# A change to a kernel

A Trainium2 kernel in Tile. Each change is traced through the code before it is run; then its result is given, and at the end why.

## The inputs

From the reference program:

~~~python
kernel_name = 'mk_macaron_d1_jaxref_r4_0ed17a'
~~~

The reference program's inputs, by name, type and shape:

~~~text
L0_attn_x: float32 [4, 1024, 512]
L0_attn_W_in: float32 [2048, 512]
L0_attn_conv_w: float32 [1024, 4]
L0_attn_conv_b: float32 [1024]
L0_attn_Wx: float32 [160, 1024]
L0_attn_dt_ln_w: float32 [128]
L0_attn_b_ln_w: float32 [16]
L0_attn_c_ln_w: float32 [16]
L0_attn_Wdt: float32 [1024, 128]
L0_attn_dt_bias: float32 [1024]
L0_attn_A: float32 [1024, 16]
L0_attn_D: float32 [1024]
L0_attn_Wout: float32 [512, 1024]
L0_ffn_gate_w: float32 [1408, 512]
L0_ffn_up_w: float32 [1408, 512]
L0_ffn_down_w: float32 [512, 1408]
L0_ffn_gate_s: float32 [1408]
L0_ffn_up_s: float32 [1408]
L0_ffn_down_s: float32 [512]
~~~

## The kernel

This version passes the check below.

~~~python
from contextlib import ExitStack
import concourse.bass as bass
import concourse.tile as tile
from concourse import mybir
from concourse.masks import make_identity
from concourse._compat import with_exitstack
F32 = mybir.dt.float32
AF = mybir.ActivationFunctionType
ALU = mybir.AluOpType
PSUM = bass.MemoryType.PSUM
P = 128
B, L, H = 4, 1024, 512
I, N, K, R = 1024, 16, 4, 128
INTER = 1408
EPS = 1e-5
KH = H // P
NI = I // P
NF = INTER // P
T = 256
J = T // P
CPB = L // T
NCS = B * CPB
Q = 32
S = P // Q
NS = N // S
BC = 2 * N
RO = R + BC
HEAD = 10
LEAD = 13
BEGUN = 7
THREE = (1, 3, 5, 8, 10, 12)
RING = 15
@with_exitstack
def macaron_kernel(ctx: ExitStack, tc: tile.TileContext, a: dict, out: bass.AP):
    nc = tc.nc
    const = ctx.enter_context(tc.tile_pool(name="const", bufs=1))
    small = ctx.enter_context(tc.tile_pool(name="small", bufs=4))
    p1 = ctx.enter_context(tc.tile_pool(name="p1", bufs=1))
    p2 = ctx.enter_context(tc.tile_pool(name="p2", bufs=2))
    p3 = ctx.enter_context(tc.tile_pool(name="p3", bufs=3))
    p4 = ctx.enter_context(tc.tile_pool(name="p4", bufs=4))
    p8 = ctx.enter_context(tc.tile_pool(name="p8", bufs=8))
    ring = ctx.enter_context(tc.tile_pool(name="ring", bufs=RING))
    dram = ctx.enter_context(tc.tile_pool(name="scratch", bufs=1, space=bass.MemoryType.DRAM))
    dram4 = ctx.enter_context(tc.tile_pool(name="scratch4", bufs=4, space=bass.MemoryType.DRAM))
    ps_a = ctx.enter_context(tc.tile_pool(name="ps_a", bufs=4, space=PSUM))
    ps_y = ctx.enter_context(tc.tile_pool(name="ps_y", bufs=1, space=PSUM))
    ps_m = ctx.enter_context(tc.tile_pool(name="ps_m", bufs=3, space=PSUM))
    yps = ps_y.tile([P, 2, T], F32, name="yps")
    ident = const.tile([P, P], F32, name="ident")
    make_identity(nc, ident)
    neg_half = const.tile([P, 4], F32, name="neg_half")
    nc.gpsimd.memset(neg_half, -0.5)
    fold = const.tile([P, Q], F32, name="fold")
    nc.vector.tensor_tensor(fold, ident[:, 0:Q], ident[:, Q : 2 * Q], ALU.add)
    for s in range(2, S):
        nc.vector.tensor_tensor(fold, fold, ident[:, s * Q : (s + 1) * Q], ALU.add)
    gate_s = const.tile([P, NF], F32, name="gate_s")
    up_s = const.tile([P, NF], F32, name="up_s")
    conv_w = const.tile([P, NI, K], F32, name="conv_w")
    conv_b = const.tile([P, NI], F32, name="conv_b")
    dt_b = const.tile([P, NI], F32, name="dt_b")
    d_w = const.tile([P, NI], F32, name="d_w")
    a_w = const.tile([P, NI * S, NS], F32, name="a_w")
    ln_w = const.tile([P, RO], F32, name="ln_w")
    ds2 = const.tile([P, H], F32, name="ds2")
    w_x = const.tile([P, NI, RO], F32, name="w_x")
    w_dt = const.tile([P, I], F32, name="w_dt")
    state = const.tile([P, NI * S, NS], F32, name="state")
    g_all = const.tile([P, NI, T], F32, name="g")
    back = const.tile([P, KH, K - 1], F32, name="back")
    def load_small():
        nc.scalar.dma_start(out=gate_s, in_=a["gate_s"])
        nc.scalar.dma_start(out=up_s, in_=a["up_s"])
        for t, n in ((conv_w, "conv_w"), (conv_b, "conv_b"), (dt_b, "dt_bias"), (d_w, "D"), (a_w, "A")):
            nc.scalar.dma_start(out=t, in_=a[n])
        for o, n, m in ((0, "dt_ln_w", R), (R, "b_ln_w", N), (R + N, "c_ln_w", N)):
            nc.scalar.dma_start(out=ln_w[:, o : o + m], in_=a[n].partition_broadcast(P))
        nc.scalar.dma_start(out=ds2, in_=a["down_s"].partition_broadcast(P))
        nc.vector.tensor_scalar(ds2, ds2, 0.5, None, ALU.mult)
    def load(**kw):
        return tc.keep_in_program_order(nc.sync.dma_start(**kw))
    def load_resident():
        load(out=w_x, in_=a["Wx"].rearrange("(k p) o -> p k o", p=P))
        load(out=w_dt, in_=a["Wdt"])
    class Work:
        def __init__(self, cost, vector, emit, blocks=(), until=None, settled=False):
            self.cost, self.vector, self.emit, self.settled = cost, vector, emit, settled
            self.blocks, self.until = blocks, until or self
    queue = []
    given, held = {}, {}
    def fetch():
        while queue and sum(map(len, held.values())) < LEAD:
            w = queue[0]
            got = given.setdefault(id(w), [])
            name, it = w.blocks[len(got)]
            t = ring.tile([P, H], F32, tag="w", name=f"w_{name}")
            load(out=t, in_=a[name][it])
            got.append(t)
            held.setdefault(id(w.until), []).append(t)
            if len(got) == len(w.blocks):
                queue.pop(0)
    stores = []
    def store(out, in_):
        stores.append([0, out, in_])
    def write(age=0):
        while stores and stores[0][0] >= age:
            _, out, in_ = stores.pop(0)
            load(out=out, in_=in_)
    pin = tc.keep_in_program_order
    deferred = []
    def defer(parts, emit):
        deferred.append([parts, emit])
    def passed(entries):
        for e in entries:
            e[0] -= 1
        while deferred and deferred[0][0] <= 0:
            deferred.pop(0)[1]()
    def settle():
        while deferred:
            deferred.pop(0)[1]()
    def do(w):
        if w.settled:
            settle()
        before = list(deferred) if w.cost else []
        if w.blocks:
            got = given.pop(id(w))
            assert len(got) == len(w.blocks)
            w.emit(got)
        else:
            w.emit()
        passed(before)
        held.pop(id(w), None)
        fetch()
        for x in stores:
            x[0] += 1
        write(2)
    NOTHING = Work(0, 0, lambda: None)
    def then(f, *args):
        return Work(0, 0, lambda: f(*args))
    def cols(t):
        return t.rearrange("p (k o) -> p k o", k=KH)
    x1 = [dram.tile([P, H], F32, name=f"x1_{r}") for r in range(B * L // P)]
    x2 = [dram.tile([P, H], F32, name=f"x2_{r}") for r in range(B * L // P)]
    def stats(src, name):
        stt = small.tile([P, nc.vector.BN_STATS_DIM], F32, tag="st", name=f"st{name}")
        mv = small.tile([P, nc.vector.BN_AGGR_DIM], F32, tag="mv", name=f"mv{name}")
        ve = small.tile([P, 1], F32, tag="ve", name=f"ve{name}")
        rs = small.tile([P, 1], F32, tag="rs", name=f"rs{name}")
        nb = small.tile([P, 1], F32, tag="nb", name=f"nb{name}")
        nc.vector.bn_stats(stt, src)
        nc.vector.bn_aggr(mv, stt)
        xn = p3.tile([P, H], F32, tag="xn", name=f"xn{name}")
        def roots():
            pin(nc.gpsimd.tensor_scalar(ve, mv[:, 1:2], EPS, None, ALU.add))
            pin(nc.gpsimd.tensor_tensor(rs, ve, neg_half[:, 0:1], ALU.pow))
            pin(nc.gpsimd.tensor_scalar(nb, mv[:, 0:1], rs, -1.0, ALU.mult, ALU.mult))
        left = [roots, lambda: pin(nc.scalar.activation(xn, src, AF.Identity, bias=nb, scale=rs))]
        def more():
            if left:
                left.pop(0)()
                defer(1, more)
        defer(1, more)
        return xn, left
    def flip(cell, dst, name, more=lambda: None):
        xn, left = cell
        while left:
            left.pop(0)()
        tp = ps_m.tile([P, KH, P], F32, tag="mm", name=f"tp{name}")
        for k in range(KH):
            nc.tensor.transpose(tp[:, k, :], xn[:, k * P : (k + 1) * P], ident)
        def out_of():
            pin(nc.scalar.copy(dst, tp))
            more()
        defer(1, out_of)
    class FFN:
        def __init__(self, name, tiles):
            self.name, self.tiles = name, tiles
            self.n = len(tiles) * P
            self.x = {}
        def load(self):
            if any(stage == 2 for stage, _ in self.tiles):
                settle()
                write()
            for t, (stage, r) in enumerate(self.tiles):
                if t in self.x:
                    continue
                x = self.x[t] = p8.tile([P, H], F32, tag="xf", name=f"xf{self.name}_{t}")
                load(out=x, in_=a["x"][r * P : (r + 1) * P, :] if stage == 1 else x2[r])
        def stats(self, t):
            return stats(self.x[t], f"f{self.name}_{t}")
        def flip(self, xn, t):
            if not hasattr(self, "xT"):
                self.xT = p1.tile([P, KH, 2 * T], F32, tag="fxT", name=f"fxT{self.name}")
            flip(xn, self.xT[:, :, t * P : (t + 1) * P], f"f{self.name}_{t}")
        def product(self, name, it, t):
            o = ps_m.tile([P, 2 * T], F32, tag="mm", name=f"{name}{self.name}_{it}")
            w = cols(t)
            for k in range(KH):
                nc.tensor.matmul(
                    o[:, : self.n], lhsT=w[:, k, :], rhs=self.xT[:, k, : self.n],
                    start=(k == 0), stop=(k == KH - 1),
                )
            return o[:, : self.n]
        def gate(self):
            self.done = 0
            def part(it):
                def emit(w):
                    if it == 0:
                        self.hd = p1.tile([P, NF, 2 * T], F32, tag="hd", name=f"hd{self.name}")
                    gp = self.product("gate_w", it, w[0])
                    nc.scalar.activation(
                        self.hd[:, it, : self.n], gp, AF.Copy, scale=gate_s[:, it : it + 1]
                    )
                    if it % 4 == 3 or it == NF - 1:
                        h = self.hd[:, self.done : it + 1, : self.n]
                        nc.scalar.activation(h, h, AF.Silu)
                        self.done = it + 1
                return Work(KH * self.n, 0, emit, [("gate_w", it)], settled=it == 0)
            return [part(it) for it in range(NF)]
        def up(self):
            def part(it):
                def emit(w):
                    up = self.product("up_w", it, w[0])
                    h = self.hd[:, it, : self.n]
                    nc.vector.scalar_tensor_tensor(h, up, up_s[:, it : it + 1], h, ALU.mult, ALU.mult)
                return Work(KH * self.n, self.n, emit, [("up_w", it)])
            return [part(it) for it in range(NF)]
        def down(self):
            wd = []
            def part(t):
                def emit(w=None):
                    wd.extend(w or [])
                    nm = f"{self.name}_{t}"
                    op = ps_m.tile([P, H], F32, tag="mm", name=f"fo{nm}")
                    for it in range(NF):
                        nc.tensor.matmul(
                            op, lhsT=self.hd[:, it, t * P : (t + 1) * P], rhs=wd[it],
                            start=(it == 0), stop=(it == NF - 1),
                        )
                    x = self.x[t]
                    tmp = p2.tile([P, H], F32, tag="tmp", name=f"tmp{nm}")
                    stage, r = self.tiles[t]
                    def scaled():
                        pin(nc.vector.tensor_tensor(tmp, op, ds2, ALU.mult))
                        defer(1, added)
                    def added():
                        pin(nc.gpsimd.tensor_tensor(x, x, tmp, ALU.add))
                        store(x1[r] if stage == 1 else out[r * P : (r + 1) * P, :], x)
                    defer(1, scaled)
                return Work(NF * H, H, emit, [("down_w", it) for it in range(NF)] if t == 0 else ())
            r = [part(t) for t in range(len(self.tiles))]
            r[0].until, r[0].settled = r[-1], True
            return r
    st = {k: {} for k in range(NCS)}
    def prep_load(k):
        settle()
        write()
        for j in range(J):
            x = st[k]["xi", j] = p4.tile([P, H], F32, tag="xi", name=f"xi{k}_{j}")
            load(out=x, in_=x1[k * J + j])
    def prep_stats(k, j):
        return stats(st[k]["xi", j], f"m{k}_{j}")
    def prep_flip(k, j, xn):
        if j == 0:
            st[k]["xnT"] = p1.tile([P, KH, K - 1 + T], F32, tag="xnT", name=f"mxT{k}")
        xnT = st[k]["xnT"]
        def edges():
            if j == 0 and k % CPB == 0:
                pin(nc.gpsimd.memset(xnT[:, :, 0 : K - 1], 0.0))
            elif j == 0:
                pin(nc.gpsimd.tensor_copy(xnT[:, :, 0 : K - 1], back))
            if j == J - 1:
                pin(nc.gpsimd.tensor_copy(back, xnT[:, :, T : T + K - 1]))
        o = K - 1 + j * P
        flip(xn, xnT[:, :, o : o + P], f"m{k}_{j}", edges)
    def prep_conv(k):
        def part(i):
            def emit(w):
                if i == 0:
                    st[k]["u"] = p2.tile([P, NI, T], F32, tag="u", name=f"u{k}")
                u = st[k]["u"]
                hp = ps_m.tile([P, 512], F32, tag="mm", name=f"hp{k}_{i}")
                w = cols(w[0])
                for kk in range(KH):
                    nc.tensor.matmul(
                        hp[:, : K - 1 + T], lhsT=w[:, kk, :], rhs=st[k]["xnT"][:, kk, :],
                        start=(kk == 0), stop=(kk == KH - 1),
                    )
                nc.scalar.activation(
                    u[:, i, :], hp[:, 0:T], AF.Identity,
                    bias=conv_b[:, i : i + 1], scale=conv_w[:, i, 0:1],
                )
                def taps():
                    for q in range(1, K):
                        pin(nc.vector.scalar_tensor_tensor(
                            u[:, i, :], hp[:, q : q + T], conv_w[:, i, q : q + 1], u[:, i, :],
                            ALU.mult, ALU.add,
                        ))
                    if i == NI - 1:
                        defer(1, lambda: pin(nc.scalar.activation(u, u, AF.Silu)))
                defer(1, taps)
            return Work(KH * T, 4 * T, emit, [("W_in", i)], settled=i == 0)
        return [part(i) for i in range(NI)]
    def prep_params(k):
        d = st[k]
        sn = [None] * J
        parts = ((0, R), (R, N), (R + N, N))
        def product(j):
            def emit():
                if j == 0:
                    d["sp"] = ps_m.tile([P, J, T], F32, tag="mm", name=f"sp{k}")
                sp = d["sp"]
                for i in range(NI):
                    nc.tensor.matmul(
                        sp[:, j, :RO], lhsT=d["u"][:, i, j * P : (j + 1) * P], rhs=w_x[:, i, :],
                        start=(i == 0), stop=(i == NI - 1),
                    )
                if j == J - 1:
                    scaled(sp)
            return Work(NI * RO, H, emit, settled=j == 0)
        def scaled(sp):
            todo = []
            for j in range(J):
                nm = f"{k}_{j}"
                sq = p1.tile([P, RO], F32, tag="sq", name=f"sq{nm}")
                ss = small.tile([P, 3], F32, tag="ss", name=f"ss{nm}")
                rr = small.tile([P, 3], F32, tag="rr", name=f"rr{nm}")
                sn[j] = p2.tile([P, RO], F32, tag="sn", name=f"sn{nm}")
                for q, (o, m) in enumerate(parts):
                    nc.scalar.activation(
                        sq[:, o : o + m], sp[:, j, o : o + m], AF.Square, accum_out=ss[:, q : q + 1]
                    )
                nc.gpsimd.tensor_scalar(ss[:, 0:1], ss[:, 0:1], 1.0 / R, EPS, ALU.mult, ALU.add)
                nc.gpsimd.tensor_scalar(ss[:, 1:3], ss[:, 1:3], 1.0 / N, EPS, ALU.mult, ALU.add)
                nc.gpsimd.tensor_tensor(rr, ss, neg_half[:, 0:3], ALU.pow)
                todo.append((j, rr))
            def weigh():
                for j, rr in todo:
                    for q, (o, m) in enumerate(parts):
                        pin(nc.vector.scalar_tensor_tensor(
                            sn[j][:, o : o + m], sp[:, j, o : o + m], rr[:, q : q + 1],
                            ln_w[:, o : o + m], ALU.mult, ALU.mult,
                        ))
            defer(1, weigh)
        def turn():
            tsT = d["tsT"] = p1.tile([P, T], F32, tag="tsT", name=f"tsT{k}")
            bcT = p1.tile([BC, T], F32, tag="bcT", name=f"bcT{k}")
            t1 = ps_m.tile([P, 2, T], F32, tag="mm", name=f"t1{k}")
            for j in range(J):
                c = slice(j * P, (j + 1) * P)
                nc.tensor.transpose(t1[:, 0, c], sn[j][:, 0:R], ident)
                nc.tensor.transpose(t1[0:BC, 1, c], sn[j][:, R:RO], ident)
            nc.vector.tensor_copy(tsT, t1[:, 0, :])
            nc.vector.tensor_copy(bcT, t1[0:BC, 1, :])
            row = dram4.tile([BC // S, S, T], F32, tag="bcd", name=f"bcd{k}")
            load(out=row.rearrange("g s t -> (g s) t"), in_=bcT)
            bc = d["bc"] = p2.tile([P, BC // S, T], F32, tag="bc", name=f"bc{k}")
            for s in range(S):
                load(
                    out=bc[s * Q : (s + 1) * Q],
                    in_=row[:, s, :].unsqueeze(0).to_broadcast([Q, BC // S, T]),
                )
            d["ready"] = True
        return [product(j) for j in range(J)] + [NOTHING, Work(2 * J * P, H, turn, settled=True)]
    def head(k, i):
        d = st[k]
        nm = f"{k}_{i}"
        dp = ps_m.tile([P, 2, T], F32, tag="mm", name=f"dp{nm}")
        z = p1.tile([P, 2, T], F32, tag="z", name=f"z{nm}")
        e = p1.tile([P, 2, T], F32, tag="e", name=f"e{nm}")
        lg = p1.tile([P, 2, T], F32, tag="lg", name=f"lg{nm}")
        dd = p2.tile([P, 2, 2, T], F32, tag="dd", name=f"dd{nm}")
        de = dd[:, :, 0, :]
        def products():
            for q in range(2):
                nc.tensor.matmul(
                    dp[:, q, :], lhsT=w_dt[:, (i + q) * P : (i + q + 1) * P], rhs=d["tsT"],
                    start=True, stop=True,
                )
        def split():
            for q in range(2):
                b = dt_b[:, i + q : i + q + 1]
                pin(nc.scalar.activation(z[:, q, :], dp[:, q, :], AF.Abs, bias=b))
                pin(nc.scalar.activation(dd[:, q, 0, :], dp[:, q, :], AF.Relu, bias=b))
        def logs():
            pin(nc.scalar.activation(z, z, AF.Exp, scale=-1.0))
            pin(nc.scalar.activation(lg, z, AF.Ln, bias=1.0))
        def correct():
            pin(nc.gpsimd.tensor_tensor(e, e, z, ALU.subtract))
            pin(nc.gpsimd.tensor_tensor(lg, lg, e, ALU.subtract))
        def complete():
            pin(nc.gpsimd.tensor_tensor(de, de, lg, ALU.add))
            pin(nc.gpsimd.tensor_tensor(dd[:, :, 1, :], de, d["u"][:, i : i + 2, :], ALU.mult))
            d["dd", i] = dd[:, 0]
            d["dd", i + 1] = dd[:, 1]
        return [
            products,
            split,
            logs,
            lambda: pin(nc.gpsimd.tensor_scalar(e, z, 1.0, 1.0, ALU.add, ALU.subtract)),
            correct,
            complete,
        ]
    def rows(k, i):
        row = st[k]["row", i] = dram4.tile([S, Q, 2 * T], F32, tag="row", name=f"row{k}_{i}")
        load(out=row.rearrange("j p t -> (j p) t"), in_=st[k]["dd", i].rearrange("p a t -> p (a t)"))
    def spread(k, i):
        rep = st[k]["rep", i] = p2.tile([P, S, 2, T], F32, tag="rep", name=f"rep{k}_{i}")
        for s in range(S):
            load(
                out=rep[s * Q : (s + 1) * Q].rearrange("p j a t -> p j (a t)"),
                in_=st[k]["row", i].rearrange("j p t -> p j t"),
            )
    def gate(k):
        def part(i):
            def emit(w):
                assert k == 0 or ("gated", i) in st[k - 1]
                gp = ps_m.tile([P, 512], F32, tag="mm", name=f"gp{k}_{i}")
                w = cols(w[0])
                for kk in range(KH):
                    nc.tensor.matmul(
                        gp[:, :T], lhsT=w[:, kk, :], rhs=st[k]["xnT"][:, kk, K - 1 :],
                        start=(kk == 0), stop=(kk == KH - 1),
                    )
                nc.scalar.copy(g_all[:, i, :], gp[:, :T])
                if i == NI - 1:
                    nc.scalar.activation(g_all, g_all, AF.Silu)
            return Work(KH * T, 0, emit, [("W_in", NI + i)])
        return [part(i) for i in range(NI)]
    def unit(k, i, g):
        d = st[k]
        rep = d["rep", i]
        first, last = k % CPB == 0, k % CPB == CPB - 1
        nm = f"{k}_{i}_{g}"
        b0 = i * S
        if g == 0:
            d["yp"] = yps[:, i % 2, :]
        yp = d["yp"]
        pr = p3.tile([P, S, T], F32, tag="pr", name=f"pr{nm}")
        for h in range(0, S, 2):
            hs = slice(h, h + 2)
            da = ps_a.tile([P, 2, T], F32, tag="da", name=f"da{nm}_{h}")
            sb = p4.tile([P, 2, T], F32, tag="sb", name=f"sb{nm}_{h}")
            for j in range(2):
                nc.scalar.activation(
                    da[:, j, :], rep[:, h + j, 0, :], AF.Exp, scale=a_w[:, b0 + h + j, g : g + 1]
                )
            nc.gpsimd.tensor_tensor(
                sb, rep[:, hs, 1, :], d["bc"][:, g : g + 1, :].to_broadcast([P, 2, T]), ALU.mult
            )
            for j in range(2):
                nc.vector.tensor_tensor_scan(
                    da[:, j, :], da[:, j, :], sb[:, j, :],
                    0.0 if first else state[:, b0 + h + j, g : g + 1], ALU.mult, ALU.add,
                )
            if not last:
                nc.scalar.copy(state[:, b0 + h : b0 + h + 2, g : g + 1], da[:, :, T - 1 : T])
            if chores:
                chores.pop(0)()
            nc.vector.tensor_tensor(
                pr[:, hs, :], da, d["bc"][:, NS + g : NS + g + 1, :].to_broadcast([P, 2, T]), ALU.mult
            )
        summed.append((k, i, g, yp, pr))
    summed = []
    def add_up():
        k, i, g, yp, pr = summed.pop(0)
        for j in range(S):
            nc.tensor.matmul(
                yp[j * Q : (j + 1) * Q, :], lhsT=fold, rhs=pr[:, j, :],
                start=(g == 0), stop=(g == NS - 1),
            )
        if g == NS - 1:
            u = st[k]["u"][:, i, :]
            nc.vector.scalar_tensor_tensor(u, u, d_w[:, i : i + 1], yp, ALU.mult, ALU.add)
    def gated(k, i):
        u = st[k]["u"][:, i, :]
        pin(nc.gpsimd.tensor_tensor(u, u, g_all[:, i, :], ALU.mult))
        st[k]["gated", i] = True
    def tail_load(k):
        for j in range(J):
            x = st[k]["xo", j] = p4.tile([P, H], F32, tag="xi", name=f"xo{k}_{j}")
            load(out=x, in_=x1[k * J + j])
    def tail(k):
        wo = []
        def part(j):
            def emit(w=None):
                wo.extend(w or [])
                assert all(("gated", i) in st[k] for i in range(NI))
                x = st[k]["xo", j]
                op = ps_m.tile([P, H], F32, tag="mm", name=f"op{k}_{j}")
                for i in range(NI):
                    nc.tensor.matmul(
                        op, lhsT=st[k]["u"][:, i, j * P : (j + 1) * P], rhs=wo[i],
                        start=(i == 0), stop=(i == NI - 1),
                    )
                nc.vector.tensor_tensor(x, x, op, ALU.add)
                if k + 1 < NCS:
                    store(x2[k * J + j], x)
            return Work(NI * H, H, emit, [("Wout", i) for i in range(NI)] if j == 0 else (), settled=j == 0)
        r = [part(j) for j in range(J)]
        r[0].until = r[-1]
        return r
    def weave(xs, by):
        r = []
        for n, w in enumerate(xs):
            r.append(w)
            r += by[n : n + 1]
        return r, by[len(xs) :]
    def flips(f, prep):
        seq = [(f, t) for t in range(len(f.tiles))] if f else []
        if prep is not None:
            seq += [(None, j) for j in range(J)]
        xn = {}
        def begin(n):
            if n < len(seq):
                of, t = seq[n]
                xn[n] = of.stats(t) if of else prep_stats(prep, t)
        def start():
            begin(0)
            begin(1)
        def part(n):
            def emit():
                of, t = seq[n]
                if of:
                    of.flip(xn[n], t)
                else:
                    prep_flip(prep, t, xn[n])
                begin(n + 2)
            return Work(KH * P, H if n + 2 < len(seq) else 0, emit)
        return [Work(0, 2 * H, start)] + [part(n) for n in range(len(seq))]
    first = [(1, r) for r in range(J, NCS * J)]
    second = [(2, r) for r in range((NCS - 1) * J)]
    beside = {}
    for k in range(NCS):
        m = 3 if k in THREE else 4
        ones = min(len(first), 4 if k == 0 else 3 if k == 1 else 2)
        twos = m - ones
        beside[k] = [first.pop(0) for _ in range(ones)] + [second.pop(0) for _ in range(twos)]
        done_1 = NCS * J - len(first)
        assert done_1 >= min(NCS, k + 3) * J
        assert all(r < (k - 1) * J for stage, r in beside[k] if stage == 2)
    last = second + [(2, r) for r in range((NCS - 1) * J, NCS * J)]
    ffn = {k: FFN(k, beside[k]) for k in range(NCS)}
    def end_load():
        for j in range(J):
            end.x[len(end.tiles) - J + j] = st[NCS - 1]["xo", j]
        end.load()
    def background(k):
        f = ffn[k]
        if k == 0:
            down, turn, params = f.down(), flips(None, 1), prep_params(1)
            ready[k] = params[-1]
            return (
                weave(gate_0[BEGUN:] + f.up(), gate(0))[0] + down[:J]
                + [then(prep_load, 1), turn[0]] + weave(down[J:], turn[1:])[0] + [then(ffn[1].load)]
                + weave(prep_conv(1), flips(ffn[1], None))[0] + [NOTHING] + params
            )
        prep = k + 1 if k + 1 < NCS else None
        gates, out_of = gate(k), tail(k - 1)
        turn = flips(None, prep) if prep is not None else []
        conv = params = []
        if prep is not None:
            conv, params = prep_conv(prep), prep_params(prep)
            ready[k] = params[-1]
        parts = [then(tail_load, k - 1)]
        if prep is not None:
            parts.append(then(prep_load, k + 1))
        parts += turn[:1]
        p = [NOTHING] * 4 + gates + turn[1:] + out_of + conv
        tiles = f.gate() + f.up()
        p = [p[n : n + 2] for n in range(0, len(p), 2)]
        p += [[NOTHING]] * 4 + [[w] for w in params]
        turn = flips(ffn[k + 1], None) if k + 1 < NCS else []
        for n, w in enumerate(tiles):
            parts.append(w)
            for q in p[n : n + 1]:
                parts += q
            if n == len(tiles) - NF and k + 1 < NCS:
                parts.append(then(ffn[k + 1].load))
            if n == len(tiles) - NF and k + 1 == NCS:
                parts.append(then(tail_load, k))
                parts.append(then(end_load))
            if n == len(tiles) - 2:
                parts += turn[:1]
        w, turn = weave(turn[1:2] + f.down(), [NOTHING] + turn[2:])
        return parts + w + turn
    ready = {}
    start = FFN("p", [(1, r) for r in range(J)])
    down, gate_0 = start.down(), ffn[0].gate()
    turn_f, turn_m = flips(ffn[0], None), flips(None, 0)
    front = flips(start, None) + start.gate() + [then(load_resident)] + start.up()
    front += [down[0], turn_f[0], down[1], then(prep_load, 0)] + turn_f[1:] + [gate_0[0], gate_0[1]]
    front += [turn_m[0], gate_0[2]] + turn_m[1:] + prep_conv(0)
    front += weave(gate_0[3:BEGUN], prep_params(0))[0]
    beside_scan = [background(k) for k in range(NCS)]
    end = FFN("e", last)
    turn = flips(end, None)
    back_end = tail(NCS - 1) + turn + end.gate() + end.up() + end.down()
    for w in front + [w for b in beside_scan for w in b] + back_end:
        if w.blocks:
            queue.append(w)
    start.load()
    load_small()
    fetch()
    ffn[0].load()
    for w in front:
        do(w)
    chores = head(0, 0)
    while chores:
        chores.pop(0)()
    for i in range(2):
        rows(0, i)
        spread(0, i)
    chores = head(0, 2)
    while chores:
        chores.pop(0)()
    units = NI * NS
    unit_t, unit_v = 3 * T // 2, S * 3 * T
    for k in range(NCS):
        more = k + 1 < NCS
        parts, n, done, vector = list(beside_scan[k]), 0, 0, 0
        total = sum(w.cost for w in parts) + units * unit_t
        total_v = sum(w.vector for w in parts) + units * unit_v
        upto = parts.index(ready[k]) + 1 if more else 0
        length = len(parts)
        def step():
            w = parts.pop(0)
            do(w)
            return w.cost, w.vector
        def ahead(tiles):
            return k + (i + tiles) // NI, (i + tiles) % NI
        for i in range(NI):
            for g in range(NS):
                unit(k, i, g)
                if i == 0 and k:
                    gated(k - 1, NI - NS + g)
                if len(summed) > 1:
                    add_up()
                n += 1
                done, vector = done + unit_t, vector + unit_v
                while parts and (
                    done * total_v < vector * total
                    or (length - len(parts)) * (units - HEAD) < upto * min(n, units - HEAD)
                ):
                    c, v = step()
                    done, vector = done + c, vector + v
                k2, i2 = ahead(2)
                if i % 2 == 0 and g == 2 and k2 < NCS:
                    assert not chores
                    rows(k2, i2)
                    rows(k2, i2 + 1)
                k2, i2 = ahead(3)
                if i % 2 == 1 and g == 1 and k2 < NCS:
                    while more and i2 == 0 and ready[k] in parts:
                        c, v = step()
                        done, vector = done + c, vector + v
                    chores += head(k2, i2)
                    chores.pop(0)()
            k2, i2 = ahead(2)
            if k2 < NCS:
                spread(k2, i2)
            if i >= 4:
                gated(k, i - 4)
        add_up()
        if not more:
            for i in range(NI - NS, NI):
                gated(k, i)
        for w in parts:
            do(w)
    for w in back_end:
        do(w)
    settle()
    write()
def _blocks(w):
    o, h = w.shape
    return w.reshape(o // P, P, h // P, P).transpose(0, 3, 2, 1)
def _columns(v):
    v = v.reshape(-1, P, *v.shape[1:])
    return v.swapaxes(0, 1)
def _scan_blocks(v):
    v = v.reshape(I // Q, Q, NS, S)
    return v.transpose(3, 1, 0, 2).reshape(P, I // Q, NS)
_LAYOUTS = {
    "x": ("L0_attn_x", lambda v: v.reshape(B * L, H)),
    "W_in": ("L0_attn_W_in", _blocks),
    "conv_w": ("L0_attn_conv_w", _columns),
    "conv_b": ("L0_attn_conv_b", _columns),
    "Wx": ("L0_attn_Wx", lambda v: v.T),
    "dt_ln_w": ("L0_attn_dt_ln_w", lambda v: v),
    "b_ln_w": ("L0_attn_b_ln_w", lambda v: v),
    "c_ln_w": ("L0_attn_c_ln_w", lambda v: v),
    "Wdt": ("L0_attn_Wdt", lambda v: v.T),
    "dt_bias": ("L0_attn_dt_bias", _columns),
    "A": ("L0_attn_A", _scan_blocks),
    "D": ("L0_attn_D", _columns),
    "Wout": ("L0_attn_Wout", lambda v: v.T.reshape(NI, P, H)),
    "gate_w": ("L0_ffn_gate_w", _blocks),
    "up_w": ("L0_ffn_up_w", _blocks),
    "down_w": ("L0_ffn_down_w", lambda v: v.T.reshape(NF, P, H)),
    "gate_s": ("L0_ffn_gate_s", _columns),
    "up_s": ("L0_ffn_up_s", _columns),
    "down_s": ("L0_ffn_down_s", lambda v: v),
}
def kernel(**inputs):
    import numpy as np
    import concourse.bacc as bacc
    from concourse.bass_utils import run_bass_kernel_spmd
    nc = bacc.Bacc("TRN2", target_bir_lowering=False, num_devices=1)
    arrays, aps = {}, {}
    for name, (given, layout) in _LAYOUTS.items():
        v = np.ascontiguousarray(layout(np.asarray(inputs[given])))
        arrays[f"in_{name}_dram"] = v
        aps[name] = nc.dram_tensor(f"in_{name}_dram", v.shape, mybir.dt.from_np(v.dtype), kind="ExternalInput").ap()
    out = nc.dram_tensor("out_0_dram", (B * L, H), F32, kind="ExternalOutput").ap()
    with tile.TileContext(nc) as tc:
        macaron_kernel(tc, aps, out)
    r = run_bass_kernel_spmd(nc, [arrays], core_ids=[0])
    return r.results[0]["out_0_dram"].reshape(B, L, H)
~~~

## The check

Each version is built for the chip and then run in the instruction-level simulator with its race detector on. The run must end, and the outputs must be finite and agree with the reference within bounds. A version can fail by a data race, a semaphore race, a deadlock, NaN or inf, wrong values, a read of memory that it has not written, or a refusal by the build. The simulator fills memory that was never written with NaN and refuses most reads of bytes that still belong to an earlier tile. Tile gives a tile its slot at its first write; tiles of one tag take their slots in the order in which the code first writes them, while other ready work may be reordered; a deadlock over slots is found when the kernel is built.

## Change 1, to the kernel above

~~~diff
--- before.py
+++ after.py
@@ -354,14 +354,17 @@
             nc.vector.tensor_copy(tsT, t1[:, 0, :])
             nc.vector.tensor_copy(bcT, t1[0:BC, 1, :])
             row = dram4.tile([BC // S, S, T], F32, tag="bcd", name=f"bcd{k}")
-            load(out=row.rearrange("g s t -> (g s) t"), in_=bcT)
             bc = d["bc"] = p2.tile([P, BC // S, T], F32, tag="bc", name=f"bc{k}")
-            for s in range(S):
-                load(
-                    out=bc[s * Q : (s + 1) * Q],
-                    in_=row[:, s, :].unsqueeze(0).to_broadcast([Q, BC // S, T]),
-                )
-            d["ready"] = True
+            def out_of():
+                load(out=row.rearrange("g s t -> (g s) t"), in_=bcT)
+            def back_in():
+                for s in range(S):
+                    load(
+                        out=bc[s * Q : (s + 1) * Q],
+                        in_=row[:, s, :].unsqueeze(0).to_broadcast([Q, BC // S, T]),
+                    )
+            defer(2, out_of)
+            defer(3, back_in)
         return [product(j) for j in range(J)] + [NOTHING, Work(2 * J * P, H, turn, settled=True)]
     def head(k, i):
         d = st[k]
@@ -398,6 +401,8 @@
             products,
             split,
             logs,
+            lambda: None,
+            lambda: None,
             lambda: pin(nc.gpsimd.tensor_scalar(e, z, 1.0, 1.0, ALU.add, ALU.subtract)),
             correct,
             complete,
~~~

### Trace

1. The hunks.
- Hunk 1, `turn` in `prep_params`: the store of `bcT` to the DRAM tile `row` (tag `bcd`) moves into `out_of`, under `defer(2, out_of)`. The four broadcast loads into `bc` (pool `p2`, tag `bc`) move into `back_in`, under `defer(3, back_in)`. `d["ready"] = True` is removed. Shapes, pools, PSUM tiles and the issuing queue (`nc.sync`) stay.
- Hunk 2, `head`: two empty chores go in after `logs`, so the list grows from 6 to 8. It touches when `e`, `lg` and `dd` (tag `dd`, `p2`) are written, and when the keys `d["dd", i]` are set.

2. Is `d["ready"]` read? The other uses of that name are the separate dict `ready[k]` of `Work` objects. No line reads the key from `st[k]`, so the removal has no effect.

3. How a deferral counts down. `do` takes `before = list(deferred) if w.cost else []` ahead of `w.emit`, then `passed(before)` decrements only those entries. Entries made inside `turn` are not decremented by that `do`. `out_of` fires at the end of the second later `do` with nonzero cost and `back_in` at the third, or both fire at a `settle()`. `NOTHING` and `then(...)` have cost 0 and decrement nothing. The list is popped from the head, so `out_of` (2) is emitted before `back_in` (3), and the write of `row` precedes its reads in code order.

4. Chunk 0: where does `turn` run? `front += weave(gate_0[3:BEGUN], prep_params(0))[0]` weaves four gates, `gate_0[3..6]`, with the four items product 0, product 1, `NOTHING`, turn. The order is gate 3, product 0, gate 4, product 1, gate 5, `NOTHING`, gate 6, turn. So turn is the last item of `front`. After `for w in front: do(w)`, `deferred` holds `[2, out_of]` and `[3, back_in]`. The turn is `settled=True`, but that `settle()` runs before its `emit`.

5. What runs between that point and the first scan unit?
- `chores = head(0, 0)` and its `while chores` loop: matmuls on `d["tsT"]`, activations and GpSimd ops. `tsT` is still written inside `turn` by `nc.vector.tensor_copy(tsT, t1[:, 0, :])`, so this read has its writer.
- `rows(0, i)` and `spread(0, i)` call only `load`.
- `chores = head(0, 2)`, drained the same way.
None of these calls `do`, `passed` or `settle`. Both entries keep their counts 2 and 3.

6. The first unit. With k = 0, i = 0, g = 0 the loop body opens with `unit(k, i, g)`, before the `while parts and (...)` that calls `step()`. Who has written `d["bc"]` of chunk 0 at this point? The key is set at once by `bc = d["bc"] = p2.tile(...)`, so Python finds the tile. For h = 0 the unit emits `nc.gpsimd.tensor_tensor(sb, rep[:, hs, 1, :], d["bc"][:, g : g + 1, :].to_broadcast([P, 2, T]), ALU.mult)`, which reads `bc[:, 0:1, :]` on all 128 partitions. It then emits the VectorE product into `pr` from `d["bc"][:, NS + g : NS + g + 1, :]`, which is `bc[:, 4:5, :]`. The only writer of `bc` is `back_in`, still in `deferred`. The chores popped inside the unit are empty at this point. The tile `bc0` is therefore read before any write in code order.

7. Can the later loads be ordered ahead of these reads? After unit (0,0,0), `length - len(parts)` is 0 and `upto * min(1, 22)` is positive, so `step()` runs. `background(0)` opens with `gate_0[7]`, `gate(0)[0]`, `gate_0[8]`, all with cost. `out_of` fires at the end of the second and `back_in` at the end of the third, no earlier than after the first unit. Dependencies follow the order in which accesses are emitted: the loads come after two GpSimd and two VectorE reads of `bc0`, so they wait for those reads. No edge runs from the loads to the reads. The read of unwritten `bc0` happens on every schedule. It is not a race, since the two accesses are ordered, in the wrong direction.

8. What the bytes hold. `bc0` is the first tile of its tag, so no earlier `bc` data lies there. A tile gets its slot at its first write, and here a read comes first. How the builder treats a read of a tile with no writer is not in the printed lines, and the Trainium skill does not say. If the read runs on NaN-filled bytes, `sb` and `pr` turn NaN, and `add_up` carries this into `yp`, `u`, `x2` and `out`.

9. Later chunks. For k = 0, `params` ends `background(0)`, so the turn for chunk 1 is also the last item of its list. Once it has run, no `do` follows until `step()` in chunk 1, which again comes after `unit(1, 0, 0)`. So `bc1` has the same fault, met later. For k from 1 to 14 the list `p` holds (4 + 8 + 2 + 2 + 8) / 2 = 12 pairs, 4 `NOTHING` and 4 params, 20 entries against 22 tiles. The turn sits at n = 19, followed by two more `up` parts and `down[0]`, which is settled. `for w in parts: do(w)` finishes these before the next chunk, so `bc2` onward is written in time.

10. `bcT` (`p1`, one slot) is now read later, by `out_of`. The next `turn` is `settled=True`, so the store is emitted before the next `bcT` is written. That closes reuse of the slot.

11. Hunk 2: do eight chores finish before `rows` needs `dd`? At odd i and g = 1, `chores += head(k2, i2)` is followed by one pop, leaving 7. Each unit pops two (h = 0, 2). Units (i,2), (i,3), (i+1,0) pop six: `split`, `logs`, two blanks, the `e` write, `correct`. Unit (i+1,1) pops `complete` at h = 0. `assert not chores` and `rows(k2, i2)` come after unit (i+1,2), with the list empty. For i = 1 this is `head(0, 4)`, and `rows(0, 4)` at i = 2 finds `dd` set. For i = 7 the chores run into the next chunk's i = 0 in the same way.

12. `dp` is read by `split`, still the second chore, so the `mm` slot is held no longer. `z` and `lg` (`p1`) live one unit longer, and the next `head` starts two values of i later, after `assert not chores`. `complete` reads `d["u"][:, i : i + 2, :]` at index i2, before `add_up` or `gated` rewrites those columns. The two prologue heads are drained whole. Hunk 2 holds.

13. Weighing. The first fault is the read of `bc0` in `unit(0, 0, 0)` before `back_in` is emitted, certain on every schedule. The same fault on `bc1` comes second. The forecast is a failure as a read of memory that was never written. NaN on the way, or a refusal at build of a tile read before its first write, are the less likely reports.

Verdict before the run: it reads memory that it has not written, or goes out of bounds (chance of passing: 3 in 100).

### Result

The version read memory that it had not written, or went out of bounds.

~~~text
RuntimeError: Attempt to read data for sbuf tensor bc0_822 (id: 158) accessed memory that's uninitialized
~~~

## Trying a fix

Step 6 already found this fault: `bc0` in the message is `bc` of chunk 0, read in `unit(0, 0, 0)` before `back_in` is emitted. The suffix 822 and id 158 are the build's own. Step 9 gives the same slip for `bc1`. One `settle()` before every chunk's first unit supplies both writes.

~~~diff
--- before.py
+++ after.py
@@ -624,4 +624,5 @@
     unit_t, unit_v = 3 * T // 2, S * 3 * T
     for k in range(NCS):
+        settle()
         more = k + 1 < NCS
         parts, n, done, vector = list(beside_scan[k]), 0, 0, 0
~~~

Chunks 0 and 1 meet pending `out_of` and `back_in` at the loop top, where both are now emitted in order before any unit. Later chunks already settle at `down[0]`. The call also emits pending `scaled`, `added` and `flip` parts sooner; their inputs are already emitted, and PSUM tiles are freed sooner. Within a chunk, the counts 2 and 3 hold back entries behind them only until `down[0]`. The remaining risk is a slot deadlock or a hidden ordering fault. Chance of passing: 90 in 100.

The patched version passed the check.

The pass confirms that emitting `out_of` and `back_in` before each chunk's first unit cures the fault (not run on a chip). For chunks 2 onward the call only emits unrelated pending entries sooner. The deferral stays but no longer crosses a chunk boundary. A `settle()` after `front` and one after `background(0)` would be narrower. "only until `down[0]`" is loose: by the counts, `back_in` already fires at the flip before it. The empty chores were not tested alone.

## Why change 1 failed

The rule comes from the code: a deferred write enters the program only when it is emitted, here by its countdown or a `settle()`, and a reader emitted earlier gets no dependency on it. The message adds that the unwritten read is refused. Before the change, the loads stood inside `turn`, ahead of every unit that reads `bc`.

A chip would be harmed too: the products into `sb` and `pr` would use whatever bytes SBUF held (not run).

The trace in hindsight. Step 6 decided it, with steps 4 and 5 showing the counts stuck at 2 and 3; these hold. Step 9 is incomplete for k from 1 to 14: the flip `turn[1]`, which has nonzero cost, stands between the two `up` parts and `down[0]`, so `back_in` fires there by its count. Its conclusion that `bc2` onward is written in time holds. Step 8 left open how a tile read before its first write is treated. The result settles it: the kernel is built, and the run stops on an uninitialized read, ahead of any NaN report. The wait of the loads on the earlier reads in step 7 is not shown by the message. The `bc1` fault of step 9 was not reached in the failing run, and the patched version closes it together with `bc0`, so no run shows it alone.

To carry over. When a write is moved under `defer`, count the `do` calls of nonzero cost and any `settle()` between that point and the first reader that needs the write. Do this first where the deferring item is last in its list, as `turn` is in `front` and in `background(0)`.
